# A change to a kernel

A Trainium2 kernel in raw Bass. Each change is traced through the code before it is run; then its result is given, and at the end why.

## The inputs

From the reference program:

~~~python
kernel_name = 'mk_gps_d1_gnn_r8_09e7db'
~~~

The reference program's inputs, by name, type and shape:

~~~text
x: float32 [6250, 512]
src: int32 [100000]
dst: int32 [100000]
L0_gnn_W_src: float32 [512, 512]
L0_gnn_b_src: float32 [512]
L0_gnn_W_dst: float32 [512, 512]
L0_gnn_b_dst: float32 [512]
L0_gnn_W_val: float32 [512, 512]
L0_gnn_b_val: float32 [512]
L0_gnn_attn_l: float32 [8, 64]
L0_gnn_attn_r: float32 [8, 64]
L0_mix_Wq: float32 [512, 512]
L0_mix_Wk: float32 [512, 512]
L0_mix_Wv: float32 [512, 512]
L0_mix_Wo: float32 [512, 512]
L0_mix_omega_q: float32 [64, 64]
L0_mix_omega_k: float32 [64, 64]
L0_ffn_gate_w: float32 [1, 512, 8]
L0_ffn_experts: float32 [8, 512, 512]
~~~

## The kernel

This version passes the check below. Parts that the changes do not touch are left out, as marked.

~~~python
import concourse.bass as bass
from concourse import mybir
from contextlib import ExitStack
FP32 = mybir.dt.float32
INT32 = mybir.dt.int32
BF16 = mybir.dt.bfloat16
ALU = mybir.AluOpType
ACT = mybir.ActivationFunctionType
AX = mybir.AxisListType
N, D = 6250, 512
E = 100000
H, F = 8, 64
P = 125
T = N // P
ET = E // P
KC = D // 128
GT = 2 * P
G = N // GT
C = H // 2
NCH = 16
CL = E // NCH
CT = CL // P
X = 8
CAP = N // X
SLOT = 112
XT = 7
XR = SLOT * XT
ROWS = X * XR
RING = 16
# ... lines 30 to 35 stand in the diff
MIDS = ET // TOPS
TB = 4
NB = -(-CT // TB)
# ... lines 39 to 45 left out
class Steps:
    def __init__(self, eng, sem, passed=None):
        self.passed = passed
        self.eng, self.sem, self.base, self.n, self.i, self.per = eng, sem, 0, 0, 0, 0
    def loop(self, i, per):
        if self.per == 0:
            self.base += self.n
        self.n, self.i, self.per = 0, i, per
    def end(self, trips):
        assert self.n == self.per, (self.n, self.per)
        self.base, self.n, self.i, self.per = self.base + trips * self.per, 0, 0, 0
    def done(self, ins, apart=False):
        self.n += 1
        ins.then_inc(self.sem, 1)
        self.eng.wait_ge(self.sem, self.i * self.per + self.base + self.n)
        if apart:
            self.eng.sem_inc(self.passed, 1)
def trips(eng, n, trip):
    trip(0)
    with eng.Fori(1, n) as i:
        trip(i)
def staggered(eng, stages, steps=None, per=0):
# ... lines 68 to 86 left out
def gps_layer(nc, x, srcT, dstT, dst, W_src, b_src, W_dst, b_dst, W_val, b_val, attn_l, attn_r,
              Wq, Wk, Wv, Wo, omega_q, omega_k, gate_w, experts, out):
    ctx = ExitStack()
    with ctx:
        def sb(name, shape, dt=FP32):
            return ctx.enter_context(nc.sbuf_tensor(name, shape, dt))
        def sem(name):
            return ctx.enter_context(nc.semaphore(name))
        def dram(name, shape):
            return nc.dram_tensor(name, shape, FP32, kind="Internal").ap()
        el_tab = dram("el_tab", (N, H))
# ... lines 98 to 100 left out
        er_starts = dram("er_starts", (E, H))
# ... lines 102 to 104 left out
        R1 = sb("R1", [128, 26024])
        R2 = sb("R2", [128, 16384])
        xnT_all = R1[:, 0:KC * N].rearrange("p (k n) -> p k n", k=KC)
# ... lines 108 to 113 left out
        EW = R2[0:P, 0:ET * H].rearrange("p (t h) -> p t h", h=H)
        WS = [R2[:, 6400 + 2048 * i:8448 + 2048 * i].rearrange("p (k n) -> p k n", k=KC) for i in range(4)]
        w_vg, w_k, w_v, w_q = WS
        w_o = WS[0]
        ring = R2[0:P, 6400:6400 + RING * D].rearrange("p (s n) -> p s n", s=RING)
        ELP = R2[0:P, 0:ET * H].rearrange("p (g c h) -> p g c h", c=NCH, h=H)
# ... lines 120 to 138 stand in the diff
        before = sb("before", [128, 128])
        omk = sb("omk", [128, 128])
        omq = sb("omq", [128, 128])
        half2 = sb("half2", [128, 2])
        bval = R2[0:P, 15616:16128]
        welr = R2[:, 16128:16192].rearrange("p (k n) -> p k n", k=KC)
        belr = R2[0:P, 16192:16208]
        gw = sb("gw", [128, KC, X])
        eps = sb("eps", [128, 1])
        kvb = R1[:, 25000:25512].rearrange("p (c n) -> p c n", c=C)
        kob = R1[:, 25512:26024].rearrange("p (c n) -> p c n", c=C)
        blank = R1[0:P, 25000:25000 + XW]
        accd = R2[0:P, 14592:14592 + T * H].rearrange("p (t h) -> p t h", t=T)
        kvacc = sb("kvacc", [128, 2, 258])
        hi_tab = sb("hi_tab", [1, T + 1], INT32)
# ... lines 154 to 168 stand in the diff
        ts2 = wk(3000, 1000)
        ts23 = ts2.rearrange("p (k n) -> p k n", k=KC)
        phi = wk(4000, 1024).rearrange("p (j n) -> p j n", j=2)
# ... lines 172 to 204 left out
        noff = sb("noff", [P, T])
        tb = [sb(f"tb{i}", [P, T]) for i in range(3)]
        sm = sb("sm", [P, 8, X])
        smi = sb("smi", [P, 4, X], INT32)
# ... lines 209 to 213 left out
        ps = ctx.enter_context(nc.psum_tensor("ps", [128, 8, 512], FP32))
        def two(b, rows=128):
            return ps[0:rows, b:b + 2, 0:500]
# ... lines 217 to 223 stand in the diff
            zero_written weights_kept tile_free vals_ready slots_ready onehot_free acc_free welr_ready
            xn_transposed v_ones fq_read kt_psum lq_read vg_psum v_copied fk_read fk_psum kt_copied qt_psum
            phi_ready kv_added kv_psum qt_copied fq_psum kvb_ready phiq_ready qkv_psum seg_t_psum negdst_ready
            f_psum cmp_ready hi_psum weights_ready weights_psum hi_ready msg_ready onehot_ready xT6_ready
            gate_read gate_psum xn2_ready xn2_transposed col_ready col_psum cnt_ready cnt_psum pre_ready
# ... lines 229 to 237 stand in the diff
        xm_out = [sem(f"xm_out{j}") for j in range(2)]
        gathered = [sem(f"gathered{q}") for q in range(PAIRS)]
        xs_loaded = [sem(f"xs_loaded{q}") for q in range(NX)]
        out_written = [sem(f"out_written{q}") for q in range(NX)]
        def rows(tab, t):
            return tab[bass.ds(t * P, P), :]
        block = ctx.enter_context(nc.Block())
        @block.sync
# ... lines 246 to 309 stand in the diff
                eng.dma_start(xT[b], xnT_all[:, :, bass.ds(g * GT, GT)]).then_inc(xT_loaded[b], 16)
            def store_val(g, b):
                for j in range(2):
                    eng.wait_ge(S["vg_read"], 2 * g + j + 1)
                    eng.dma_start(rows(val_tab, 2 * g + j), vout[:, j, :]).then_inc(val_written[j], 16)
            load_xT(0, 0, None)
            def zero_xs(t):
                eng.dma_start(rows(xs_tab, t), blank).then_inc(S["zero_written"], 16)
            def trip(i):
                load_xT(2 * i + 1, 1, 4 * i)
                store_val(2 * i, 0)
                zero_xs(4 * i)
                zero_xs(4 * i + 1)
                load_xT(2 * i + 2, 0, 4 * i + 2)
# ... lines 324 to 330 stand in the diff
            eng.dma_start(xs_tab[N:ROWS, :], blank[0:ROWS - N, :]).then_inc(S["zero_written"], 16)
            eng.wait_ge(S["lq_psum"], G)
# ... lines 333 to 339 stand in the diff
                    eng.wait_ge(xm_out[j], 16 * g)
                    eng.dma_start(xm[0:P, j, :], rows(x, 2 * g + j)).then_inc(xm_in[j], 16)
                for j in range(2):
                    eng.wait_ge(S["xm_ready"], 2 * g + j + 1)
                    eng.dma_start(rows(xm_tab, 2 * g + j), xm[0:P, j, :]).then_inc(xm_out[j], 16)
# ... lines 345 to 347 left out
            eng.wait_ge(S["wo_psum"], 2 * G)
# ... lines 349 to 379 left out
            for e_ in range(X):
                eng.dma_start(exp_w[:, e_, :, :], experts[e_].rearrange(wv4, p=128)).then_inc(S["experts_loaded"], 16)
            eng.wait_ge(S["scattered"], 16 * T)
            eng.wait_ge(S["x1_kept"], 16 * T)
            def trip(i):
                for m in range(2 * XT):
                    n, q, r = 2 * XT * i + m, m % NX, 2 * i + m // NX
                    eng.wait_ge(out_written[q], 16 * r)
                    eng.dma_start(xs[q], xs_tab[bass.ds(n * SLOT, SLOT), :]).then_inc(xs_loaded[q], 16)
            trips(eng, X // 2, trip)
            for q in range(NX):
                eng.wait_ge(out_written[q], 16 * X)
# ... lines 392 to 397 stand in the diff
            for t_ in (ident, halves, half2, before):
                st.done(eng.memset(t_[:, :], 0.0))
# ... lines 400 to 404 left out
            st.done(eng.affine_select(out=ident[:, :], in_=ident[:, :], compare_op=ALU.not_equal, fill=1.0, base=0,
                                      pattern=[[-1, 128]], channel_multiplier=1))
            st.done(eng.affine_select(out=before[:, :], in_=before[:, :], compare_op=ALU.is_ge, fill=1.0, base=0,
                                      pattern=[[-1, 128]], channel_multiplier=1))
            for r in range(2):
# ... lines 410 to 423 stand in the diff
                for t in range(T):
                    eng.indirect_dma_start(out=look[:, w_ * t:w_ * t + w_].bitcast(INT32), out_offset=None, in_=tab_,
# ... lines 426 to 451 stand in the diff
            st.done(eng.memset(one125[:, :], float(P)))
            st.done(eng.memset(zrow[:, :], 0.0))
# ... lines 454 to 456 left out
            eng.sem_inc(S["iota_ready"], 1)
            for j in range(2):
                eng.wait_ge(val_written[j], 16 * G)
            def gather_pair(u):
                for s in range(2):
                    eng.indirect_dma_start(out=ring[:, (2 * u + s) % RING, :], out_offset=None, in_=val_tab[:, :],
                                           in_offset=bass.IndirectOffsetOnAxis(ap=src_i[:, 2 * u + s:2 * u + s + 1], axis=0))\
# ... lines 464 to 490 left out
        def _(pe):
            pe.sem_inc(S["tile_free"], RING)
            pe.sem_inc(S["onehot_free"], 2)
            pe.sem_inc(S["acc_free"], 2)
# ... lines 495 to 529 stand in the diff
            pe.wait_ge(S["elr_ready"], G)
            pe.wait_ge(S["v_ones"], 1)
            def group(g, b, u):
                pe.wait_ge(xT_loaded[b], 16 * (u + 1))
                pe.wait_ge(S["fq_read"], g)
                for c in range(C):
                    for k in range(KC):
                        last = mm(chunk(0, c, 0, GT), w_k[:, k, 128 * c:128 * c + 128], xT[b][:, k, :], k == 0, k == KC - 1)
                last.then_inc(S["kt_psum"], 1)
                pe.wait_ge(S["lq_read"], g)
                def values(j):
                    pe.wait_ge(S["vg_read"], 2 * g + j)
                    for k in range(KC):
                        last = mm(ps[0:P, 2, :], xT[b][:, k, j * P:j * P + P], w_vg[:, k, :], k == 0, k == KC - 1)
                    last.then_inc(S["vg_psum"], 1)
                    pe.wait_ge(S["v_copied"], 2 * g + j)
                    for k in range(KC):
                        last = mm(ps[0:P, 3, :], xT[b][:, k, j * P:j * P + P], w_v[:, k, :], k == 0, k == KC - 1)
# ... lines 548 to 579 left out
            def trip(i):
                group(2 * i, 0, i)
                group(2 * i + 1, 1, i)
# ... lines 583 to 669 left out
            def trip(i):
                pe.wait_ge(S["col_ready"], i + 1)
                mm(ps[0:P, 0, 0:X], ones[0:P, 0:P], sm[:, 0, :]).then_inc(S["col_psum"], 1)
# ... lines 673 to 696 left out
            def product(n, s, e_):
                pe.wait_ge(S["xsT_copied"], n + 1)
                pe.wait_ge(S["y_ready"], max(n - 1, 0) if isinstance(n, int) else n - 1)
                for k in range(KC):
                    last = mm(ps[0:SLOT, 6 + s, :], xsT[s][:, k * SLOT:k * SLOT + SLOT],
                              exp_w[:, bass.ds(e_, 1), k, :].rearrange("p a n -> p (a n)"), k == 0, k == KC - 1)
                last.then_inc(S["y_psum"], 1)
            def trip(i, final=False):
                for m in range(2 * XT):
                    if not (final and m == 2 * XT - 1):
                        turn_xs(i * 2 * XT + m + 1, (m + 1) % 2)
                    product(i * 2 * XT + m, m % 2, 2 * i + m // XT)
# ... lines 709 to 712 left out
            trip(X // 2 - 1, True)
        @block.scalar
# ... lines 715 to 746 stand in the diff
                fn(ts, two(0), ACT.Copy, scale=SCALE).then_inc(S["kt_copied"], 1)
                fn(ts2, two(0), ACT.Square, scale=SCALE).then_inc(S["kt_copied"], 1)
                def v_copy(j):
                    act.wait_ge(S["v_psum"], 2 * g + j + 1)
                    act.wait_ge(S["kv_psum"], g)
                    fn(vext[0:P, j, :, 0:128], ps[0:P, 3, :].rearrange("p (c n) -> p c n", c=C), ACT.Copy).then_inc(S["v_copied"], 1)
                v_copy(0)
                for j in range(2):
                    act.wait_ge(S["fk_read"], 4 * g + 2 * j + 2)
                    fn(phi[0:P, j, :], phi[0:P, j, :], ACT.Exp).then_inc(S["kexp_done"], 1)
# ... lines 757 to 766 left out
            def trip(g):
                group(g)
# ... lines 769 to 796 left out
            def block_onehots(c):
                lo = act.value_load(hi_tab[0:1, bass.ds(c, 1)], min_val=0, max_val=ET // 2 - 1)
                hi = act.value_load(hi_tab[0:1, bass.ds(c + 1, 1)], min_val=0, max_val=ET // 2 - 1)
# ... lines 800 to 804 left out
                fn(iota_f[0:P, :], iota_f[0:P, :], ACT.Identity, bias=one125[0:P, :]).then_inc(S["act_step"], 1)
                act.wait_ge(S["act_step"], 2 * (hi + c) + 2 + c + 1)
# ... lines 807 to 809 left out
            def copy_sums(c, hi):
                act.wait_ge(S["onehot_free"], 2 * (hi + c) + 2 + 2)
                a = c % 2
                fn(acc[:, bass.ds(c, 1), 0:D].rearrange("p a n -> p (a n)"), ps[0:P, bass.ds(2 * a, 1), :].rearrange("p a n -> p (a n)"), ACT.Copy)\
                    .then_inc(S["block_summed"], 1)
# ... lines 815 to 821 stand in the diff
            def last_xn2(c):
                if isinstance(c, int) and c >= T - 4:
                    copy_xn2(c)
            staggered(act, ((0, lambda c: copy_sums(c, block_onehots(c))), (2, deviation2), (4, last_xn2)))
            def trip(i):
                for s in range(2):
                    n = 2 * i + s
                    act.wait_ge(S["xs_transposed"], n + 1)
                    act.wait_ge(S["y_psum"], max(n - 1, 0) if isinstance(n, int) else n - 1)
                    fn(xsT[s], ps[:, 4 + s, 0:KC * SLOT], ACT.Copy).then_inc(S["xsT_copied"], 1)
            trips(act, X * XT // 2, trip)
# ... lines 833 to 868 stand in the diff
                st.done(v.tensor_tensor(out=l3, in0=row, in1=node.unsqueeze(2).to_broadcast([P, T, n]), op=ALU.is_lt))
                st.done(v.tensor_reduce(out=out_, in_=l3, axis=AX.X, op=ALU.add))
            def look_at(n):
# ... lines 872 to 878 stand in the diff
                st.done(v.tensor_copy(slot_g[:, :], start))
                v.sem_inc(S["row_ready"], 1)
            def first_tile():
                v.wait_ge(S["looked_up"], 16 * T)
                below(look_at(MIDS), MIDS, tmp)
                st.done(v.scalar_tensor_tensor(out=start, in0=start, scalar=float(MIDS), in1=tmp, op0=ALU.mult, op1=ALU.add))
                st.done(v.tensor_scalar(start, start, -1.0, 0.0, ALU.add, ALU.max))
                st.done(v.tensor_copy(slot_g[:, :], start))
                v.sem_inc(S["row_ready"], 1)
            def first_edge():
                v.wait_ge(S["looked_up"], 32 * T)
                below(look_at(P), P, tmp)
# ... lines 891 to 900 stand in the diff
                st.done(v.scalar_tensor_tensor(out=start, in0=tmp, scalar=float(1 - NCH * CL), in1=start, op0=ALU.mult, op1=ALU.add))
# ... lines 902 to 928 stand in the diff
            def trip(g):
                st.loop(g, 3)
                def values(j):
                    v.wait_ge(S["vg_psum"], 2 * g + j + 1)
                    v.wait_ge(val_written[j], 16 * g)
                    v.tensor_tensor(out=vout[:, j, :], in0=ps[0:P, 2, :], in1=bval[:, :], op=ALU.add).then_inc(S["vg_read"], 1)
# ... lines 935 to 975 left out
            def add_x(g):
                for j in range(2):
                    v.wait_ge(S["wo_psum"], 2 * g + j + 1)
                    v.wait_ge(xm_in[j], 16 * (g + 1))
                    v.tensor_tensor(out=xm[0:P, j, :], in0=xm[0:P, j, :], in1=ps[0:P, 4 + j, :], op=ALU.add).then_inc(S["xm_ready"], 1)
# ... lines 981 to 987 left out
            add_x(G - 1)
            st.done(v.tensor_reduce(out=same[:, 0:X], in_=ident[:, :].rearrange("q (a b) -> q b a", b=X), axis=AX.X, op=ALU.add))
# ... lines 990 to 995 stand in the diff
            st.done(v.tensor_copy(scan_d, scan_m.bitcast(INT32)))
            v.sem_inc(S["dst_read"], 1)
# ... lines 998 to 1041 left out
            def messages(u):
                for s in range(2):
                    v.wait_ge(S["vals_ready"], 2 * u + s + 1)
                    r3 = ring[:, bass.ds((2 * u + s) % RING, 1), :].rearrange("p a (h f) -> p (a h) f", h=H)
                    w_ = EW[:, bass.ds(2 * u + s, 1), :].rearrange("p a h -> p (a h)").unsqueeze(2).to_broadcast([P, H, F])
                    v.tensor_tensor(out=r3, in0=r3, in1=w_, op=ALU.mult).then_inc(S["msg_ready"], 1)
            def block_messages(c):
                lo = v.value_load(hi_tab[0:1, bass.ds(c, 1)], min_val=0, max_val=ET // 2 - 1)
                hi = v.value_load(hi_tab[0:1, bass.ds(c + 1, 1)], min_val=0, max_val=ET // 2 - 1)
# ... lines 1051 to 1053 left out
            def read_gates(t):
                v.wait_ge(S["gate_psum"], t + 1)
                v.tensor_scalar(gK[:, bass.ds(t * X, X)], ps[0:P, 6, 0:X], 1e-10, None, ALU.max).then_inc(S["gate_read"], 1)
            def slot_of(t):
                return xmb[0:P, bass.ds(t % 4, 1), :].rearrange("p a n -> p (a n)")
# ... lines 1059 to 1065 stand in the diff
                    .then_inc(S["xn2_ready"], 1)
            def make_x1(t):
                v.wait_ge(S["acc_free"], t + 3)
# ... lines 1069 to 1080 left out
                v.tensor_copy(x1_row(t, D, D + 2), mv[0:P, 0, :]).then_inc(S["var_ready"], 1)
# ... lines 1082 to 1095 left out
            def trip(i):
                st.loop(i, 6)
                st.done(v.tensor_tensor(out=te(gB), in0=te(gK), in1=over_e(sa[:, :]), op=ALU.mult))
                st.done(v.tensor_reduce(out=sm[:, 0, :], in_=et(gB), axis=AX.X, op=ALU.add))
                v.sem_inc(S["col_ready"], 1)
                v.wait_ge(S["col_psum"], i + 1)
                st.done(v.reciprocal(sm[:, 2, :], ps[0:P, 0, 0:X]))
                st.done(v.tensor_tensor(out=te(gB), in0=te(gK), in1=over_t(sm[:, 2, :]), op=ALU.mult))
                st.done(v.tensor_reduce(out=sr[:, :], in_=te(gB), axis=AX.X, op=ALU.add))
                st.done(v.reciprocal(sa[:, :], sr[:, :]))
# ... lines 1106 to 1176 left out
            def trip(i, final=False):
                for m in range(2 * XT):
                    n = 2 * XT * i + m
                    if not (final and m + 2 >= 2 * XT):
                        norm_xs(n + 2, m + 2, 2 * i + (m + 2) // XT)
                    finish(n, m)
# ... lines 1183 to 1209 left out
~~~

## The check

Each version is built for the chip and then run in the instruction-level simulator with its race detector on. The run must end, and the outputs must be finite and agree with the reference within bounds. A version can fail by a data race, a semaphore race, a deadlock, NaN or inf, wrong values, a read of memory that it has not written, or a refusal by the build. The simulator fills memory that was never written with NaN and refuses most reads of bytes that still belong to an earlier tile.

## Change 1, to the kernel above

~~~diff
--- before.py
+++ after.py
@@ -30,6 +30,9 @@
 PAIRS = RING // 2
 BEHIND = 3
 LAG = 5
+NXI = 6
+LOGLAG = 2
+ERAT = 300
 XW = D + 4
 NX = XT
 TOPS = 25
@@ -120,19 +123,19 @@
         ert = R2[0:P, 8448:8448 + ET * H].rearrange("p (g c h) -> p g c h", c=NCH, h=H)
         scan_x = R2[:, 8448:8448 + CL]
         tops = R2[0:P, 14592:14592 + ET].bitcast(INT32)
-        cthr = R2[0:P, 15400:15415]
         look = R2[0:P, 0:ET * H]
         exp_w = R2[:, 0:X * KC * D].rearrange("p (e k n) -> p e k n", e=X, k=KC)
-        s_wsrc = R1[:, 0:2048].rearrange("p (k n) -> p k n", k=KC)
-        s_wdst = R1[:, 2048:4096].rearrange("p (k n) -> p k n", k=KC)
-        s_prod = R1[:, 4096:6144].rearrange("p (k n) -> p k n", k=KC)
-        s_al = R1[:, 6144:6656]
-        s_ar = R1[:, 6656:7168]
-        s_bs = R1[:, 7168:7680]
-        s_bd = R1[:, 7680:8192]
+        s_wsrc = R2[:, 6400:8448].rearrange("p (k n) -> p k n", k=KC)
+        s_wdst = R2[:, 8448:10496].rearrange("p (k n) -> p k n", k=KC)
+        s_prod = R2[:, 10496:12544].rearrange("p (k n) -> p k n", k=KC)
+        s_al = R2[:, 12544:13056]
+        s_ar = R2[:, 13056:13568]
+        s_bs = R2[:, 13568:14080]
+        s_bd = R2[:, 14080:14592]
         src_i = sb("src_i", [P, ET], INT32)
         dst_i = sb("dst_i", [P, ET], INT32)
         negdst = sb("negdst", [P, ET])
+        elr_all = negdst[:, :].rearrange("p (a t h) -> p a t h", a=2, h=H)
         ident = sb("ident", [128, 128])
         ones = sb("ones", [128, 128])
         halves = sb("halves", [128, 128])
@@ -154,15 +157,13 @@
         work = sb("work", [128, 6400])
         def wk(a, n):
             return work[:, a:a + n]
-        x_in = [wk(1024 * b, 1024).rearrange("p (j n) -> p j n", j=2) for b in range(2)]
-        xn = [wk(2048 + 1024 * b, 1024).rearrange("p (j n) -> p j n", j=2) for b in range(2)]
-        elr_sb = [wk(a_, 32).rearrange("p (j n) -> p j n", j=2) for a_ in (4096, 6200)]
+        x_in = [wk(1024 * b, 1024).rearrange("p (j n) -> p j n", j=2) for b in range(NXI)]
+        ln_st6 = [wk(6144 + 12 * b, 12).rearrange("p (j n) -> p j n", j=2) for b in range(2)]
+        ln_mv = [wk(6168 + 4 * b, 4).rearrange("p (j n) -> p j n", j=2) for b in range(2)]
+        ln_std = [wk(6176 + 2 * b, 2) for b in range(2)]
+        ln_rstd = [wk(6180 + 2 * b, 2) for b in range(2)]
         st6 = wk(4128, 12).rearrange("p (j n) -> p j n", j=2)
         mv = wk(4140, 4).rearrange("p (j n) -> p j n", j=2)
-        std = wk(4144, 2)
-        rstd = wk(4146, 2)
-        xT1 = [wk(4200 + 1000 * b, 1000) for b in range(2)]
-        xT13 = [a_.rearrange("p (k n) -> p k n", k=KC) for a_ in xT1]
         xT = [wk(1000 * b, 1000).rearrange("p (k n) -> p k n", k=KC) for b in range(2)]
         ts = wk(2000, 1000)
         ts3 = ts.rearrange("p (k n) -> p k n", k=KC)
@@ -217,7 +218,7 @@
         def chunk(b, k, lo, n, rows=128):
             return ps[0:rows, b + k // 2, (k % 2) * GT + lo:(k % 2) * GT + lo + n]
         names = """elr_params omega_params xn_ready xnT_ready elr_ready idx_loaded val_params proj_params consts_ready
-            row_ready er_back elr_psum v_psum vg_read lq_psum wo_loaded er_started ert_loaded xm_ready wo_psum
+            row_ready er_tab_written er_zeroed er_ready heads_loaded heads_written el_written ln_var ln_std elr_psum v_psum vg_read lq_psum wo_loaded er_started ert_loaded xm_ready wo_psum
             attn_ready dst_loaded ends_ready ends_written segmax_ready sp_passed xm_back x1_ready x1_kept
             block_summed experts_loaded scattered y_ready xs_normed xs_transposed
             pool_step pool_passed tops_loaded node_ready looked_up starts_moved chunk_er logits_in iota_ready
@@ -229,9 +230,7 @@
             pre_psum gA_ready gT_psum trial_ready trial_psum xsT_copied y_psum act_step var_ready std_ready kexp_done qexp_done el_t_copied dst_read
             er_t_copied shifted dve_step dve_passed dve_misc""".split()
         S = {n: sem(n) for n in names}
-        x_loaded = [sem(f"x_loaded{b}") for b in range(2)]
-        elr_written = [sem(f"elr_written{b}") for b in range(2)]
-        xT_kept = [sem(f"xT_kept{b}") for b in range(2)]
+        x_loaded = [sem(f"x_loaded{b}") for b in range(NXI)]
         xT_loaded = [sem(f"xT_loaded{b}") for b in range(2)]
         val_written = [sem(f"val_written{j}") for j in range(2)]
         xm_in = [sem(f"xm_in{j}") for j in range(2)]
@@ -246,64 +245,41 @@
         def _(sp_):
             eng = sp_
             wv4 = "(k p) n -> p k n"
-            eng.dma_start(s_wsrc, W_src.rearrange(wv4, p=128)).then_inc(S["elr_params"], 16)
-            eng.dma_start(s_wdst, W_dst.rearrange(wv4, p=128)).then_inc(S["elr_params"], 16)
-            for d_, a_ in ((s_al, attn_l.rearrange("h f -> (h f)")), (s_ar, attn_r.rearrange("h f -> (h f)")),
-                           (s_bs, b_src), (s_bd, b_dst)):
-                eng.dma_start(d_, a_.partition_broadcast(128)).then_inc(S["elr_params"], 16)
-            with nc.allow_non_contiguous_dma(reason="small"):
-                eng.dma_start(gw[:, :, :], gate_w.rearrange("o (k p) e -> p (o k) e", p=128)).then_inc(S["omega_params"], 16)
-            def load_x(g, b, used):
-                if used is not None:
-                    eng.wait_ge(S["xn_ready"], used)
-                for j in range(2):
-                    eng.dma_start(x_in[b][0:P, j, :], rows(x, 2 * g + j)).then_inc(x_loaded[b], 16)
-            def keep_xT(g, b):
-                eng.wait_ge(S["xnT_ready"], g + 1)
-                eng.dma_start(xnT_all[:, :, bass.ds(g * GT, GT)], xT13[b]).then_inc(xT_kept[b], 16)
+            def load_x(g):
+                if g >= NXI:
+                    eng.wait_ge(S["xn_transposed"], g - NXI + 1)
+                eng.dma_start(x_in[g % NXI][0:P, :, :], x[g * GT:(g + 1) * GT, :].rearrange("(j p) n -> p j n", p=P)).then_inc(x_loaded[g % NXI], 16)
             el_v = el_tab.rearrange("(t p) h -> p t h", p=P)
             er_v = er_tab.rearrange("(t p) h -> p t h", p=P)
-            def store_logits(g, b):
+            def store_el(g):
                 eng.wait_ge(S["elr_ready"], g + 1)
-                eng.dma_start(el_v[:, bass.ds(2 * g, 2), :], elr_sb[b][0:P, :, 0:H]).then_inc(elr_written[b], 16)
-                eng.dma_start(er_v[:, bass.ds(2 * g, 2), :], elr_sb[b][0:P, :, H:2 * H]).then_inc(elr_written[b], 16)
-            load_x(0, 0, None)
-            def trip(i):
-                load_x(2 * i + 1, 1, 4 * i)
-                keep_xT(2 * i, 0)
-                if not isinstance(i, int):
-                    store_logits(2 * i - 2, 0)
-                load_x(2 * i + 2, 0, 4 * i + 2)
-                keep_xT(2 * i + 1, 1)
-                if not isinstance(i, int):
-                    store_logits(2 * i - 1, 1)
-            trip(0)
-            eng.dma_start(src_i[:, :], srcT).then_inc(S["idx_loaded"], 16)
-            eng.dma_start(dst_i[:, :], dstT).then_inc(S["idx_loaded"], 16)
-            eng.dma_start(bval[:, :], b_val.partition_broadcast(P)).then_inc(S["val_params"], 16)
-            eng.dma_start(w_vg, W_val.rearrange(wv4, p=128)).then_inc(S["val_params"], 16)
-            for w_, m_ in ((w_k, Wk), (w_v, Wv), (w_q, Wq)):
-                eng.dma_start(w_, m_.rearrange(wv4, p=128)).then_inc(S["proj_params"], 16)
-            eng.wait_ge(S["consts_ready"], 1)
-            for o_, m_ in ((omk, omega_k), (omq, omega_q)):
-                for r in range(2):
-                    eng.dma_start(o_[F * r:F * r + F, F * r:F * r + F], m_).then_inc(S["omega_params"], 16)
+                eng.dma_start(el_v[:, 2 * g:2 * g + 2, :], elr_all[:, 0, 2 * g:2 * g + 2, :]).then_inc(S["el_written"], 16)
+            for g in range(NXI):
+                load_x(g)
             with nc.allow_non_contiguous_dma(reason="32-byte rows"):
-                with eng.Fori(1, G // 2) as i:
-                    trip(i)
-                keep_xT(G - 1, 0)
-                for g in range(G - 3, G):
-                    store_logits(g, g % 2)
-                for b in range(2):
-                    eng.wait_ge(elr_written[b], 32 * (G // 2 + 1 - b))
-                eng.wait_ge(S["row_ready"], 4)
-                eng.dma_start(look[:, 0:T * H].rearrange("p (t h) -> p t h", h=H), er_v).then_inc(S["er_back"], 16)
-                eng.dma_start(smi[0:NCH, 0, 0:1], dst.rearrange("(c r) -> c r", c=NCH)[:, 0:1]).then_inc(S["er_back"], 16)
-            for b in range(2):
-                eng.wait_ge(xT_kept[b], 16 * (G // 2 + 1 - b))
-            eng.wait_ge(S["elr_psum"], G)
-            for b in range(2):
-                eng.wait_ge(elr_written[b], 32 * (G // 2 + 1 - b))
+                for g in range(G):
+                    if g + NXI < G:
+                        load_x(g + NXI)
+                    if g >= LOGLAG + 1:
+                        store_el(g - LOGLAG - 1)
+                    if g == 10:
+                        eng.wait_ge(S["consts_ready"], 2)
+                        eng.dma_start(er_starts.rearrange("(p a r) h -> p a (r h)", p=P, a=16),
+                                      blank[:, 0:400].unsqueeze(1).to_broadcast([P, 16, 400])).then_inc(S["er_zeroed"], 16)
+                        eng.wait_ge(S["welr_ready"], 1)
+                        eng.dma_start(w_k, Wk.rearrange(wv4, p=128)).then_inc(S["proj_params"], 16)
+                    if g == 13:
+                        eng.dma_start(w_vg, W_val.rearrange(wv4, p=128)).then_inc(S["val_params"], 16)
+                        eng.dma_start(bval[:, :], b_val.partition_broadcast(P)).then_inc(S["val_params"], 16)
+                        for o_, m_ in ((omk, omega_k), (omq, omega_q)):
+                            for r in range(2):
+                                eng.dma_start(o_[F * r:F * r + F, F * r:F * r + F], m_).then_inc(S["omega_params"], 16)
+                    if g == 16:
+                        for w_, m_ in ((w_v, Wv), (w_q, Wq)):
+                            eng.dma_start(w_, m_.rearrange(wv4, p=128)).then_inc(S["proj_params"], 16)
+                for g in range(G - LOGLAG - 1, G):
+                    store_el(g)
+            eng.wait_ge(S["xnT_ready"], G)
             def load_xT(g, b, used):
                 if used is not None:
                     eng.wait_ge(S["v_psum"], used)
@@ -324,7 +300,12 @@
                 store_val(2 * i + 1, 1)
                 zero_xs(4 * i + 2)
                 zero_xs(4 * i + 3)
-            trips(eng, G // 2, trip)
+            trip(0)
+            eng.wait_ge(S["er_ready"], 1)
+            with nc.allow_non_contiguous_dma(reason="32-byte rows"):
+                eng.dma_start(er_v, elr_all[:, 1, :, :]).then_inc(S["er_tab_written"], 16)
+            with eng.Fori(1, G // 2) as i:
+                trip(i)
             store_val(G - 1, 0)
             for t in range(T - 2, T):
                 zero_xs(t)
@@ -333,7 +314,10 @@
             eng.dma_start(w_o, Wo.rearrange(wv4, p=128)).then_inc(S["wo_loaded"], 16)
             for j in range(2):
                 eng.wait_ge(val_written[j], 16 * G)
-            eng.wait_ge(S["er_started"], 16 * (T + 1))
+            eng.wait_ge(S["er_started"], 16 * T)
+            eng.wait_ge(S["chunk_er"], 16)
+            eng.dma_start(er_starts[0:NCH, :], sm[0:NCH, 0, :]).then_inc(S["heads_written"], 16)
+            eng.wait_ge(S["heads_written"], 16)
             eng.dma_start(R2[0:P, 8448:8448 + ET * H], er_starts.rearrange("(p r) h -> p (r h)", p=P)).then_inc(S["ert_loaded"], 16)
             def trip(g):
                 for j in range(2):
@@ -392,6 +376,10 @@
         @block.gpsimd
         def _(eng):
             st = Steps(eng, S["pool_step"], S["pool_passed"])
+            node, start, nxt = noff[:, :], tb[0][:, :], tb[1][:, :]
+            st.done(eng.iota(node, pattern=[[P, T]], base=0, channel_multiplier=1, allow_small_or_imprecise_dtypes=True))
+            st.done(eng.memset(nxt, float(E)))
+            eng.sem_inc(S["node_ready"], 1)
             for t_ in (omk, omq):
                 st.done(eng.memset(t_[:, :], 0.0))
             eng.sem_inc(S["consts_ready"], 1)
@@ -410,14 +398,6 @@
                 st.done(eng.memset(halves[F * r:F * r + F, F * r:F * r + F], 1.0))
                 st.done(eng.memset(half2[F * r:F * r + F, r:r + 1], 1.0))
             eng.sem_inc(S["consts_ready"], 1)
-            node, start, nxt = noff[:, :], tb[0][:, :], tb[1][:, :]
-            eng.dma_start(tops, dstT[0, :].partition_broadcast(P)).then_inc(S["tops_loaded"], 16)
-            st.done(eng.memset(look, 0.0))
-            eng.dma_start(er_starts.rearrange("(p r) h -> p (r h)", p=P), look).then_inc(S["tops_loaded"], 16)
-            st.done(eng.iota(node, pattern=[[P, T]], base=0, channel_multiplier=1, allow_small_or_imprecise_dtypes=True))
-            st.done(eng.memset(nxt, float(E)))
-            st.done(eng.iota(cthr, pattern=[[CL, NCH - 1]], base=CL, channel_multiplier=0, allow_small_or_imprecise_dtypes=True))
-            eng.sem_inc(S["node_ready"], 1)
             for n, tab_ in enumerate((dstT[0:1, :].rearrange("o (a b) -> (o a) b", b=MIDS), dst.rearrange("(a b) -> a b", b=P))):
                 w_ = tab_.shape[1]
                 eng.wait_ge(S["row_ready"], n + 1)
@@ -426,26 +406,29 @@
                                            in_offset=bass.IndirectOffsetOnAxis(ap=slot_g[:, t:t + 1], axis=0)).then_inc(S["looked_up"], 16)
             eng.wait_ge(S["row_ready"], 3)
             eng.dma_start(start_tab, start).then_inc(S["starts_moved"], 16)
+            eng.wait_ge(S["el_written"], 16 * G)
+            eng.wait_ge(S["idx_loaded"], 32)
+            def gather_logits(lo, hi):
+                for t in range(lo, hi):
+                    eng.indirect_dma_start(out=ELP[:, t % CT, t // CT, :], out_offset=None, in_=el_tab[:, :],
+                                           in_offset=bass.IndirectOffsetOnAxis(ap=src_i[:, t:t + 1], axis=0)).then_inc(S["logits_in"], 16)
+            gather_logits(0, 4)
             eng.wait_ge(S["starts_moved"], 16)
             eng.dma_start(nxt[0:P - 1, :], start_tab[1:P, :]).then_inc(S["starts_moved"], 16)
             eng.dma_start(nxt[P - 1:P, 0:T - 1], start_tab[0:1, 1:T]).then_inc(S["starts_moved"], 16)
-            eng.wait_ge(S["row_ready"], 4)
-            eng.wait_ge(S["er_back"], 32)
+            gather_logits(4, ERAT)
+            eng.wait_ge(S["er_tab_written"], 16)
+            eng.wait_ge(S["heads_loaded"], 16)
             eng.indirect_dma_start(out=sm[0:NCH, 0, :], out_offset=None, in_=er_tab[:, :],
                                    in_offset=bass.IndirectOffsetOnAxis(ap=smi[0:NCH, 0, 0:1], axis=0)).then_inc(S["chunk_er"], 16)
+            eng.wait_ge(S["er_zeroed"], 16)
+            eng.wait_ge(S["row_ready"], 4)
+            eng.wait_ge(S["er_ready"], 1)
             for t in range(T):
                 eng.indirect_dma_start(out=er_starts[:, :], out_offset=bass.IndirectOffsetOnAxis(ap=slot_s[:, t:t + 1], axis=0),
-                                       in_=look[:, t * H:t * H + H], in_offset=None,
+                                       in_=elr_all[:, 1, t, :], in_offset=None,
                                        bounds_check=E - 1, oob_is_err=False).then_inc(S["er_started"], 16)
-            eng.wait_ge(S["chunk_er"], 16)
-            eng.wait_ge(S["er_started"], 16 * T)
-            eng.dma_start(er_starts[0:NCH, :], sm[0:NCH, 0, :]).then_inc(S["er_started"], 16)
-            eng.wait_ge(S["idx_loaded"], 32)
-            for b in range(2):
-                eng.wait_ge(xT_kept[b], 16 * (G // 2 + 1 - b))
-            for t in range(ET):
-                eng.indirect_dma_start(out=ELP[:, t % CT, t // CT, :], out_offset=None, in_=el_tab[:, :],
-                                       in_offset=bass.IndirectOffsetOnAxis(ap=src_i[:, t:t + 1], axis=0)).then_inc(S["logits_in"], 16)
+            gather_logits(ERAT, ET)
             eng.wait_ge(S["xm_ready"], 2 * G)
             eng.wait_ge(S["wo_psum"], 2 * G)
             st.done(eng.iota(iota_f[0:P, :], pattern=[[1, P]], base=0, channel_multiplier=0, allow_small_or_imprecise_dtypes=True))
@@ -495,35 +478,36 @@
             def mm(o, l, r, start=True, stop=True):
                 return pe.matmul(o, l, r, start=start, stop=stop)
             pe.wait_ge(S["consts_ready"], 2)
-            pe.wait_ge(S["welr_ready"], 1)
-            def logits(g, b):
-                pe.wait_ge(S["xnT_ready"], g + 1)
-                pe.wait_ge(S["elr_ready"], g)
-                for j in range(2):
-                    for k in range(KC):
-                        last = mm(ps[0:P, 4, 16 * j:16 * j + 16], xT13[b][:, k, j * P:j * P + P], welr[:, k, :], k == 0, k == KC - 1)
-                last.then_inc(S["elr_psum"], 1)
-            def turn(g, b, copied):
-                if copied is not None:
-                    pe.wait_ge(S["xnT_ready"], copied)
+            def turn(g, s):
+                if not isinstance(g, int) or g >= 2:
+                    pe.wait_ge(S["xnT_ready"], g - 1)
                 for j in range(2):
                     pe.wait_ge(S["xn_ready"], 2 * g + j + 1)
                     for k in range(KC):
-                        last = pe.transpose(chunk(2 * b, k, j * P, P), xn[b][0:P, j, 128 * k:128 * k + 128], ident[0:P, 0:P])
-                    last.then_inc(S["xn_transposed"], 1)
-            turn(0, 0, None)
-            turn(1, 1, None)
-            logits(0, 0)
+                        last = pe.transpose(chunk(2 * (s % 2), k, j * P, P), x_in[s][0:P, j, 128 * k:128 * k + 128], ident[0:P, 0:P])
+                last.then_inc(S["xn_transposed"], 1)
+            def logits(g, s):
+                pe.wait_ge(S["xnT_ready"], g + 1)
+                if not isinstance(g, int) or g >= 2:
+                    pe.wait_ge(S["elr_ready"], g - 1)
+                if isinstance(g, int) and g == 0:
+                    pe.wait_ge(S["welr_ready"], 1)
+                for j in range(2):
+                    for k in range(KC):
+                        last = mm(ps[0:P, 4 + s, 16 * j:16 * j + 16], xnT_all[:, k, bass.ds(g * GT + j * P, P)], welr[:, k, :], k == 0, k == KC - 1)
+                last.then_inc(S["elr_psum"], 1)
             def trip(i):
-                turn(2 * i, 0, 2 * i - 1)
-                logits(2 * i - 1, 1)
-                turn(2 * i + 1, 1, 2 * i)
-                logits(2 * i, 0)
-            with pe.Fori(1, G // 2) as i:
+                for b in range(NXI):
+                    g = NXI * i + b
+                    turn(g, b)
+                    if not isinstance(g, int) or g >= LOGLAG:
+                        logits(g - LOGLAG, (b - LOGLAG) % 2)
+            trip(0)
+            with pe.Fori(1, G // NXI) as i:
                 trip(i)
-            turn(G - 1, 0, G - 2)
-            logits(G - 2, 1)
-            logits(G - 1, 0)
+            turn(G - 1, 0)
+            for g in range(G - LOGLAG - 1, G):
+                logits(g, g % 2)
             pe.wait_ge(S["val_params"], 32)
             pe.wait_ge(S["proj_params"], 48)
             pe.wait_ge(S["omega_params"], 80)
@@ -715,32 +699,44 @@
         def _(act):
             st = Steps(act, S["act_step"])
             fn = act.activation
+            wv4 = "(k p) n -> p k n"
+            act.dma_start(tops, dstT[0, :].partition_broadcast(P)).then_inc(S["tops_loaded"], 16)
+            act.dma_start(s_wsrc, W_src.rearrange(wv4, p=128)).then_inc(S["elr_params"], 16)
+            act.dma_start(s_wdst, W_dst.rearrange(wv4, p=128)).then_inc(S["elr_params"], 16)
+            for d_, a_ in ((s_al, attn_l.rearrange("h f -> (h f)")), (s_ar, attn_r.rearrange("h f -> (h f)")),
+                           (s_bs, b_src), (s_bd, b_dst)):
+                act.dma_start(d_, a_.partition_broadcast(128)).then_inc(S["elr_params"], 16)
+            act.dma_start(src_i[:, :], srcT).then_inc(S["idx_loaded"], 16)
+            act.dma_start(dst_i[:, :], dstT).then_inc(S["idx_loaded"], 16)
+            with nc.allow_non_contiguous_dma(reason="small"):
+                act.dma_start(gw[:, :, :], gate_w.rearrange("o (k p) e -> p (o k) e", p=128)).then_inc(S["omega_params"], 16)
+                act.dma_start(smi[0:NCH, 0, 0:1], dst.rearrange("(c r) -> c r", c=NCH)[:, 0:1]).then_inc(S["heads_loaded"], 16)
             act.wait_ge(S["consts_ready"], 2)
-            def deviation(g):
-                for j in range(2):
-                    act.wait_ge(S["var_ready"], 2 * g + j + 1)
-                    fn(std[0:P, j:j + 1], mv[0:P, j, 1:2], ACT.Sqrt, bias=eps[0:P, :]).then_inc(S["std_ready"], 1)
-            def copy_xT(g, b, kept):
-                act.wait_ge(S["xn_transposed"], 2 * g + 2)
-                if kept is not None:
-                    act.wait_ge(xT_kept[b], 16 * kept)
-                    act.wait_ge(S["elr_psum"], 2 * kept - 1 + b)
-                fn(xT1[b], two(2 * b), ACT.Copy).then_inc(S["xnT_ready"], 1)
-            deviation(0)
-            copy_xT(0, 0, None)
-            deviation(1)
-            copy_xT(1, 1, None)
-            deviation(2)
-            with act.Fori(1, G // 2) as i:
-                copy_xT(2 * i, 0, i)
-                deviation(2 * i + 1)
-                copy_xT(2 * i + 1, 1, i)
-                deviation(2 * i + 2)
-            copy_xT(G - 1, 0, G // 2)
-            for b in range(2):
-                act.wait_ge(elr_written[b], 32 * (G // 2 + 1 - b))
-            for b in range(2):
-                act.wait_ge(xT_kept[b], 16 * (G // 2 + 1 - b))
+            def deviation(g, s):
+                act.wait_ge(S["ln_var"], g + 1)
+                fn(ln_std[s][0:P, :], ln_mv[s][0:P, :, 1], ACT.Sqrt, bias=eps[0:P, :]).then_inc(S["ln_std"], 1)
+            def copy_xT(g, s):
+                act.wait_ge(S["xn_transposed"], g + 1)
+                fn(xnT_all[:, :, bass.ds(g * GT, GT)].rearrange("p (b q) n -> p b q n", q=2),
+                   two(2 * s).rearrange("p b (q n) -> p b q n", q=2), ACT.Copy).then_inc(S["xnT_ready"], 1)
+            def copy_logits(g, s):
+                act.wait_ge(S["elr_psum"], g + 1)
+                fn(elr_all[:, :, bass.ds(2 * g, 2), :], ps[0:P, 4 + s, 0:32].rearrange("p (j a h) -> p a j h", j=2, a=2), ACT.Copy)\
+                    .then_inc(S["elr_ready"], 1)
+            def trip(i):
+                for b in range(NXI):
+                    g = NXI * i + b
+                    deviation(g + 1, (b + 1) % 2)
+                    copy_xT(g, b % 2)
+                    if not isinstance(g, int) or g >= LOGLAG:
+                        copy_logits(g - LOGLAG, (b - LOGLAG) % 2)
+            deviation(0, 0)
+            trip(0)
+            with act.Fori(1, G // NXI) as i:
+                trip(i)
+            copy_xT(G - 1, 0)
+            for g in range(G - LOGLAG - 1, G):
+                copy_logits(g, g % 2)
             def group(g):
                 act.wait_ge(S["kt_psum"], g + 1)
                 act.wait_ge(S["phiq_ready"], g)
@@ -815,7 +811,7 @@
                 fn(accd[:, bass.ds(c, 1), :].rearrange("p a n -> p (a n)"), ps[0:P, bass.ds(2 * a + 1, 1), 0:H].rearrange("p a n -> p (a n)"), ACT.Copy)\
                     .then_inc(S["acc_free"], 1)
             def deviation2(t):
-                act.wait_ge(S["var_ready"], T + t + 1)
+                act.wait_ge(S["var_ready"], t + 1)
                 fn(stds[0:P, bass.ds(t % 2, 1)], acc[:, bass.ds(t, 1), D + 1:D + 2].rearrange("p a n -> p (a n)"), ACT.Sqrt, bias=eps[0:P, :])\
                     .then_inc(S["std_ready"], 1)
             onehots(0, 0)
@@ -833,36 +829,6 @@
         @block.vector
         def _(v):
             st = Steps(v, S["dve_step"], S["dve_passed"])
-            v.wait_ge(S["elr_params"], 96)
-            for w_, a_, o_ in ((s_wsrc, s_al, 0), (s_wdst, s_ar, H)):
-                st.done(v.tensor_tensor(out=s_prod, in0=w_, in1=a_.unsqueeze(1).to_broadcast([128, KC, D]), op=ALU.mult))
-                st.done(v.tensor_reduce(out=welr[:, :, o_:o_ + H], in_=s_prod.rearrange("p k (h f) -> p k h f", h=H), axis=AX.X, op=ALU.add))
-            for b_, a_, o_ in ((s_bs, s_al, 0), (s_bd, s_ar, H)):
-                st.done(v.tensor_tensor(out=b_, in0=b_, in1=a_, op=ALU.mult))
-                st.done(v.tensor_reduce(out=belr[:, o_:o_ + H], in_=b_[0:P, :].rearrange("p (h f) -> p h f", h=H), axis=AX.X, op=ALU.add))
-            v.sem_inc(S["welr_ready"], 1)
-            def norm(g, b, u):
-                v.wait_ge(x_loaded[b], 32 * (u + 1))
-                for j in range(2):
-                    st.done(v.bn_stats(out=st6[0:P, j, :], in_=x_in[b][0:P, j, :]), apart=True)
-                    v.bn_aggr(out=mv[0:P, j, :], in_=st6[0:P, j, :]).then_inc(S["var_ready"], 1)
-                for j in range(2):
-                    v.wait_ge(S["std_ready"], 2 * g + j + 1)
-                    st.done(v.reciprocal(rstd[0:P, j:j + 1], std[0:P, j:j + 1]))
-                    v.tensor_scalar(xn[b][0:P, j, :], x_in[b][0:P, j, :], mv[0:P, j, 0:1], rstd[0:P, j:j + 1], ALU.subtract, ALU.mult)\
-                        .then_inc(S["xn_ready"], 1)
-            def add_bias(g, b, u):
-                v.wait_ge(S["elr_psum"], g + 1)
-                v.wait_ge(elr_written[b], 32 * u)
-                v.tensor_tensor(out=elr_sb[b][0:P, :, :], in0=ps[0:P, 4, 0:32].rearrange("p (j n) -> p j n", j=2),
-                                in1=belr[:, :].unsqueeze(1).to_broadcast([P, 2, 2 * H]), op=ALU.add).then_inc(S["elr_ready"], 1)
-            def trip(i):
-                st.loop(i, 8)
-                for b in range(2):
-                    v.wait_ge(S["xn_transposed"], 4 * i)
-                    norm(2 * i + b, b, i)
-                    if not isinstance(i, int) or i > 0:
-                        add_bias(2 * i + b - 2, b, i - 1)
             node, start, nxt, tmp = noff[:, :], tb[0][:, :], tb[1][:, :], tb[2][:, :]
             def below(row, n, out_):
                 l3 = look[:, 0:T * n].rearrange("p (t n) -> p t n", n=n)
@@ -872,7 +838,7 @@
                 return look[:, 0:T * n].bitcast(INT32).rearrange("p (t n) -> p t n", n=n)
             def first_top():
                 v.wait_ge(S["node_ready"], 1)
-                v.wait_ge(S["tops_loaded"], 32)
+                v.wait_ge(S["tops_loaded"], 16)
                 top_row = tops.rearrange("p (a b) -> p a b", b=MIDS)[:, :, 0]
                 below(top_row.unsqueeze(1).to_broadcast([P, T, TOPS]), TOPS, start)
                 st.done(v.tensor_scalar(start, start, -1.0, 0.0, ALU.add, ALU.max))
@@ -891,10 +857,9 @@
                 st.done(v.scalar_tensor_tensor(out=start, in0=start, scalar=float(P), in1=tmp, op0=ALU.mult, op1=ALU.add))
                 v.sem_inc(S["row_ready"], 1)
             def first_row():
-                c3 = look[:, 0:T * (NCH - 1)].rearrange("p (t n) -> p t n", n=NCH - 1)
-                st.done(v.tensor_tensor(out=c3, in0=start.unsqueeze(2).to_broadcast([P, T, NCH - 1]),
-                                        in1=cthr.unsqueeze(1).to_broadcast([P, T, NCH - 1]), op=ALU.is_ge))
-                st.done(v.tensor_reduce(out=tmp, in_=c3, axis=AX.X, op=ALU.add))
+                st.done(v.tensor_scalar(tmp, start, float(CL), None, ALU.is_ge))
+                for c in range(2, NCH):
+                    st.done(v.scalar_tensor_tensor(out=tmp, in0=start, scalar=float(c * CL), in1=tmp, op0=ALU.is_ge, op1=ALU.add))
                 v.wait_ge(S["starts_moved"], 48)
                 st.done(v.tensor_tensor(out=nxt, in0=start, in1=nxt, op=ALU.is_lt))
                 st.done(v.tensor_scalar(start, start, float(NCH), float(-E), ALU.mult, ALU.add))
@@ -902,27 +867,57 @@
                 st.done(v.tensor_tensor(out=start, in0=start, in1=nxt, op=ALU.mult))
                 st.done(v.tensor_scalar(slot_s[:, :], start, float(E), None, ALU.add))
                 v.sem_inc(S["row_ready"], 1)
+            def stats(g, b, u):
+                v.wait_ge(x_loaded[b % NXI], 16 * (u + 1))
+                for j in range(2):
+                    st.done(v.bn_stats(out=ln_st6[b % 2][0:P, j, :], in_=x_in[b % NXI][0:P, j, :]), apart=True)
+                    last = v.bn_aggr(out=ln_mv[b % 2][0:P, j, :], in_=ln_st6[b % 2][0:P, j, :])
+                last.then_inc(S["ln_var"], 1)
+            def norm(g, b):
+                s_ = b % 2
+                v.wait_ge(S["ln_std"], g + 1)
+                st.done(v.reciprocal(ln_rstd[s_][0:P, :], ln_std[s_][0:P, :]))
+                for j in range(2):
+                    x_ = x_in[b][0:P, j, :]
+                    v.tensor_scalar(x_, x_, ln_mv[s_][0:P, j, 0:1], ln_rstd[s_][0:P, j:j + 1], ALU.subtract, ALU.mult)\
+                        .then_inc(S["xn_ready"], 1)
+            def fold_logit_weights():
+                v.wait_ge(S["elr_params"], 96)
+                for w_, a_, o_ in ((s_wsrc, s_al, 0), (s_wdst, s_ar, H)):
+                    st.done(v.tensor_tensor(out=s_prod, in0=w_, in1=a_.unsqueeze(1).to_broadcast([128, KC, D]), op=ALU.mult))
+                    st.done(v.tensor_reduce(out=welr[:, :, o_:o_ + H], in_=s_prod.rearrange("p k (h f) -> p k h f", h=H), axis=AX.X, op=ALU.add))
+                for b_, a_, o_ in ((s_bs, s_al, 0), (s_bd, s_ar, H)):
+                    st.done(v.tensor_tensor(out=b_, in0=b_, in1=a_, op=ALU.mult))
+                    st.done(v.tensor_reduce(out=belr[:, o_:o_ + H], in_=b_[0:P, :].rearrange("p (h f) -> p h f", h=H), axis=AX.X, op=ALU.add))
+                st.done(v.tensor_tensor(out=belr[:, 0:H], in0=belr[:, 0:H], in1=belr[:, H:2 * H], op=ALU.add))
+                v.sem_inc(S["welr_ready"], 1)
+            def add_bias():
+                v.wait_ge(S["elr_ready"], G)
+                er_ = elr_all[:, 1, :, :]
+                v.tensor_tensor(out=er_, in0=er_, in1=belr[:, 0:H].unsqueeze(1).to_broadcast([P, T, H]), op=ALU.add).then_inc(S["er_ready"], 1)
+            def trip(i):
+                if not isinstance(i, int):
+                    st.loop(i, 3 * NXI)
+                for b in range(NXI):
+                    g = NXI * i + b
+                    stats(g + 1, b + 1, i + (b + 1) // NXI)
+                    norm(g, b)
+                    if isinstance(g, int) and g == 1:
+                        fold_logit_weights()
+            first_top()
+            stats(0, 0, 0)
             trip(0)
-            st.end(1)
-            first_top()
-            st.n -= 8
-            trip(1)
-            st.end(2)
-            for step_, lo_, hi_ in ((first_tile, 2, 6), (first_edge, 6, 11), (first_row, 11, G // 2)):
-                st.n -= 8 * lo_
-                with v.Fori(lo_, hi_) as i:
-                    trip(i)
-                st.end(hi_)
-                step_()
-            v.wait_ge(S["xn_transposed"], 2 * G - 2)
-            norm(G - 1, 0, G // 2)
-            for g in range(G - 3, G):
-                add_bias(g, g % 2, g // 2)
-            for b in range(2):
-                v.wait_ge(elr_written[b], 32 * (G // 2 + 1 - b))
-            v.wait_ge(S["elr_psum"], G)
-            for b in range(2):
-                v.wait_ge(xT_kept[b], 16 * (G // 2 + 1 - b))
+            st.n -= 3 * NXI
+            with v.Fori(1, G // NXI - 1) as i:
+                trip(i)
+            st.end(G // NXI - 1)
+            first_tile()
+            trip(G // NXI - 1)
+            norm(G - 1, 0)
+            add_bias()
+            first_edge()
+            first_row()
+            v.wait_ge(S["xn_transposed"], G)
             v.memset(vext[:, :, :, 128:129], 1.0).then_inc(S["v_ones"], 1)
             v.wait_ge(S["val_params"], 32)
             v.wait_ge(S["consts_ready"], 2)
@@ -990,6 +985,8 @@
             for a_ in (8, 16, 32, 64):
                 st.done(v.tensor_copy(same[:, a_:2 * a_], same[:, 0:a_]))
             v.wait_ge(S["idx_loaded"], 32)
+            v.wait_ge(S["er_started"], 16 * T)
+            v.wait_ge(S["er_tab_written"], 16)
             st.done(v.tensor_scalar(negdst[:, :], dst_i[:, :], -1.0, None, ALU.mult))
             v.sem_inc(S["negdst_ready"], 1)
             v.wait_ge(S["dst_loaded"], 16 * NCH)
@@ -1059,7 +1056,7 @@
             def x1_row(t, lo, hi):
                 return acc[:, bass.ds(t, 1), lo:hi].rearrange("p a n -> p (a n)")
             def norm_x1(t):
-                v.wait_ge(S["std_ready"], T + t + 1)
+                v.wait_ge(S["std_ready"], t + 1)
                 st.done(v.reciprocal(x1_row(t, D + 1, D + 2), stds[0:P, bass.ds(t % 2, 1)]))
                 v.wait_ge(S["xn2_transposed"], t)
                 v.tensor_scalar(xn2b[0:P, :], x1_row(t, 0, D), x1_row(t, D, D + 1), x1_row(t, D + 1, D + 2), ALU.subtract, ALU.mult)\
~~~

### Trace

1. Hunks, in order.
- Constants: NXI=6, LOGLAG=2, ERAT=300. `cthr` goes. `s_*` move from R1 to R2 6400:14592. `elr_all` is a view of `negdst`.
- `work`: six `x_in` buffers and `ln_*` rings replace `xn`, `xT1`, `elr_sb`.
- Semaphores: eight names added, `er_back` removed, `x_loaded` becomes six, `elr_written` and `xT_kept` go.
- Sync: new x loads, `store_el`, zeroing of `er_starts` from `blank`, parameter loads at g=10, 13, 16; later the `er_tab` write and the head rows.
- GpSimd: early iota, reordered gathers and scatters.
- PE: transposes from `x_in`, logits from `xnT_all`, banks 0-5.
- ScalarE: issues the small DMAs, writes `xnT_all` and `elr_all` from PSUM.
- VectorE: `stats`, `norm`, `fold_logit_weights`, one `add_bias`, new `first_row`; later two waits before `negdst`, and the `std_ready` wait (on ScalarE the `var_ready` wait) without the T offset.

2. Space and shapes. `x_in` takes 6*1024 = 6144 columns; `ln_rstd[1]` ends at 6184, inside 6400. `elr_all` is 2*50*8 = 800 = ET columns. `s_bd` ends at 14592, where `tops` begins; `tops` ends at 15392, below `bval` at 15616 and `welr` at 16128. The zeroing is 125*16*400 = 800000 elements = E*H, and 400 is below XW = 516.

3. Do weight loads overwrite the `s_*` inputs? `w_k` covers `s_wdst`, `w_vg` covers `s_wsrc`, `w_v` covers `s_prod`, `w_q` covers the four vectors. All are issued after `eng.wait_ge(S["welr_ready"], 1)` at g=10. That increment follows the last `st.done` of `fold_logit_weights`. Counts: six DMAs give `elr_params` 96; `val_params` 32; `proj_params` 48; `omega_params` 16+64 = 80. These equal the waits.

4. The x ring. Loads 0-5 wait for nothing; `load_x(6)` waits for `xn_transposed` 1, which is `turn(0)`. For g=24 the load goes to buffer 0 as its fifth, value 80. VectorE in trip 3, b=5 calls `stats(24, 6, 4)` and waits for `x_loaded[0]` 80. Only one load per buffer can be in flight, because each reload follows the transpose of the preceding contents, so 16 counts cannot mix. In-place `norm` is ordered before PE by `xn_ready`, 2g+j+1.

5. Could the two-slot statistics be overwritten early? `stats(g+1)` reuses the slot of g-1. Its `bn_stats` is waited for by `st.done` before `bn_aggr`, and `norm(g-1)` ran earlier on the strict FIFO of VectorE. `deviation(g+1)` waits for `ln_var` g+2, which comes after the reciprocal of `norm(g-1)`. `norm(g)` reads mean and deviation after `ln_std` g+1, which itself follows `ln_var`. The Trainium skill warns that a same-engine scalar read straight after its write is stale; the reciprocal is closed by `st.done`, and the mean by the trip through ScalarE.

6. Step counts. `first_top`, `stats(0)` and `trip(0)` run with `per`=0. `trip(0)` has 6*3 = 18 steps plus 9 in the fold. `st.n -= 18`, then `st.loop(i, 18)` at i=1 gives base+18 = the true count. `st.end(3)` adds 54 to a base that is 18 short, and the two dynamic trips added 36: exact. The static `trip(3)` carries on from there. Two `apart` steps per g give 50 in all, the same as before.

7. PSUM. `turn(g)` writes banks 0-1 or 2-3 after `xnT_ready` g-1, so copy g-2 has ended. `logits(g)` writes bank 4 or 5 after `elr_ready` g-1. Parities hold: 6i is even, and g=24 uses slot 0. Trip 3 ends with `logits(21)`; the tail does 22, 23, 24. The next phase starts after `elr_ready` 25 and, through `logits(24)`, `xnT_ready` 25. The ScalarE views agree: chunk k sits at bank k//2, column 250*(k%2), and logits columns are j, a, h.

8. Is there a cycle? ScalarE issues `deviation(g+1)` before `copy_xT(g)`; that needs `stats(g+1)`, hence load g+1, hence the transpose of g-5, which needs copy g-7 at most. No cycle. `logits(0)` waits for `welr_ready`, produced after `norm(1)`, which does not need logits. `first_tile` waits for 50 GpSimd gathers, which need only `row_ready` 1. `first_row` waits for `starts_moved` 48; GpSimd needs `row_ready` 3 and `el_written` 400 first, and both come without `first_row`. `er_tab_written` follows sync's `trip(0)`, which needs VectorE past `first_row`; GpSimd has issued the moves by then. No wait closes on itself.

9. `look` against `ELP`. Both start R2 at column 0. The first logit gather follows `row_ready` 3, raised after `first_edge` reduced `look`. The new `first_row` no longer touches `look`: one `is_ge` plus c=2..15 makes 15 thresholds = NCH-1, the old number.

10. `elr_all` shares bytes with `negdst`. Who still reads it when `negdst` is written? VectorE waits for `er_started` 800 and `er_tab_written` 16. The scatters are issued after GpSimd waited for `el_written` 400, so the el stores have ended as well. All readers are covered.

11. `er_starts`. The scatters wait for `er_zeroed`. The head write waits for `er_started` 800 and `chunk_er`, and the read-back waits for `heads_written`. The old 16*(T+1) becomes 16*T with the head DMA on its own semaphore. Moving both biases into er leaves el[src]+er[dst] unchanged; `belr` is summed before `welr_ready`.

12. Reuse of `work`. `load_xT` follows `xnT_ready` 25, ScalarE writes `ts` after `xn_transposed` 25, VectorE waits for `xn_transposed` G before `vext`. All transposes have read `x_in` by then.

13. `blank` overlaps `kvb`. The zeroing DMA at g=10 reads `blank`; is its end ordered before `kvb` is written? GpSimd waits for `er_zeroed`, but no printed line carries that to the writer of `kvb`. The writer and its wait are left out, as is the first fill of `blank`. The later `zero_xs` DMAs read the same bytes from the same queue, and all 25 value groups separate the accesses in time. The Trainium skill does not order completion by queue alone, so this stays a possible weakness, not a shown race.

14. Operands: the dynamic slice of `xnT_all` as a matmul operand and as a ScalarE output stays inside 6250 columns; no GpSimd operand is in PSUM, and the ScalarE DMAs are plain copies. The `var_ready` and `std_ready` counts now start at the second norm, matching t+1.

15. Weighing: counts, slots, banks and waits close. The riskiest new access is `elr_all` over `negdst`, closed by `v.wait_ge(S["er_started"], 16 * T)` together with GpSimd's `el_written` wait. The one open point is the `blank` read, a possible race. The forecast is that the version passes.

Verdict before the run: it passes the check (chance of passing: 70 in 100).

### Result

The version was refused by the build.

~~~text
AssertionError: a register-held lhsT / LDWEIGHTS address is not supported with float32 operands
  line 507, in _: trip(i)
  line 504, in trip: logits(g - LOGLAG, (b - LOGLAG) % 2)
  line 497, in logits: last = mm(ps[0:P, 4 + s, 16 * j:16 * j + 16], xnT_all[:, k, bass.ds(g * GT + j * P, P)], welr[:, k, :], k == 0, k == KC - 1)
  line 479, in mm: return pe.matmul(o, l, r, start=start, stop=stop)
~~~

## Trying a fix

The message says that a float32 `lhsT` may not have its address in a register. In `logits` the second argument of `mm` is `xnT_all[:, k, bass.ds(g * GT + j * P, P)]`. Inside `with pe.Fori(1, G // NXI) as i:` the value `g = NXI * i + b` is held in a register, so the stationary address is too. The earlier `xT13[b]` was chosen by a Python index. The change set the fault off by reading `xnT_all` directly. One repair is to give static column offsets. With G=25 and NXI=6 only trips 1, 2 and 3 are dynamic, so a Python loop in PE supplies them and keeps the single copy of x transposed. Swapping operands would transpose the result. At the other printed matmuls the left operands are static; `exp_w` is sliced dynamically only as the moving operand.

~~~diff
--- before.py
+++ after.py
@@ -504,5 +504,5 @@
                         logits(g - LOGLAG, (b - LOGLAG) % 2)
             trip(0)
-            with pe.Fori(1, G // NXI) as i:
+            for i in range(1, G // NXI):
                 trip(i)
             turn(G - 1, 0)
~~~

With Python integers for `i`, groups 6 to 23 get fixed addresses, while every wait and increment keeps its value and order: 25 of each of `xn_transposed` and `elr_psum`. Buffer and bank parities are unchanged. The other engines may keep their loops. The new cost is more PE instructions. The remaining risk is a fault that the build refusal hid, above all the read of `blank` by the zeroing DMA against the later write of `kvb`, whose wait is left out. Chance of passing: 66 in 100.

The patched version passed the check.

The run confirms that fixed stationary addresses clear the refusal and that the whole change then passes; the patched version was not run on a chip. The patch cures the fault and adds no order. It gives up the loop form of the PE trips. The forecast's "groups 6 to 23 get fixed addresses" is false: in trips 1 to 3 `logits` receives `g - LOGLAG`, groups 4 to 21. The `blank` worry was a guess at left-out lines.

## Why change 1 failed

The deciding rule comes from the message: the builder refuses a float32 matmul whose stationary operand has its address held in a register. The tries place that operand rightly. Before the change `b` was a Python integer and `xT13[b][:, k, j * P:j * P + P]` a fixed slice of a staging buffer, so the device loop over groups never reached a stationary address. The static `trip(0)` and the tail calls of the changed version were fixed as well.

On a chip. The build refuses this version, so no program exists and nothing reaches a chip.

The trace in hindsight. Step 14 went wrong: "the dynamic slice of `xnT_all` as a matmul operand and as a ScalarE output stays inside 6250 columns". It checked the range and never asked which operand of the matmul the slice was, or whether a register-held address is allowed there for float32. The printed code shows the position (second argument of `mm`), the dtype (the default `dt=FP32` of `sb`) and the `Fori`. Another visible sign is that the unchanged `product` puts `bass.ds(e_, 1)` on the moving side and keeps `xsT[s]` fixed. The refusal itself is stated only by the message.

Step 9 says that the first logit gather "follows `row_ready` 3, raised after `first_edge` reduced `look`", which holds. Step 13's open point, the `blank` read by the zeroing DMA, was called possible; the patched version leaves those lines as they were and passed with the race detector on. Step 15's "The one open point is the `blank` read" was wrong: the register-held stationary operand was open too.

To carry over. When a change moves a float32 matmul operand from a fixed buffer to a slice indexed by a device loop, check whether it is the stationary operand: the builder refuses a register-held address there, while the moving operand has one in this kernel's `product`.
